# A change to a kernel

A Trainium2 kernel in raw Bass. Each change is traced through the code before it is run; then its result is given, and at the end why.

## The inputs

From the reference program:

~~~python
kernel_name = 'mk_audio_tower_d1_tok_aud1d768_r4_a12a73'
~~~

The reference program's inputs, by name, type and shape:

~~~text
x: float32 [64, 4000]
L0_tok_mel_filters: float32 [40, 51]
L0_tok_dct: float32 [13, 40]
L0_tok_w_proj: float32 [13, 192]
L0_tok_b_proj: float32 [192]
L0_attn_W_lin: float32 [576, 192]
L0_attn_b_lin: float32 [576]
L0_attn_conv_w: float32 [576, 1, 3]
L0_attn_conv_b: float32 [576]
L0_attn_W_out: float32 [192, 192]
L0_attn_b_out: float32 [192]
L0_attn_h_param: float32 [2, 192, 512]
L0_attn_win_b: float32 [1, 192, 1]
L0_attn_alphas: float32 [1, 192, 1]
L0_attn_Bmat: float32 [2, 1, 192, 1]
L0_ffn_ln1_w: float32 [192]
L0_ffn_ln2_w: float32 [192]
L0_ffn_c_attn_w: float32 [576, 192]
L0_ffn_c_proj_w: float32 [192, 192]
L0_ffn_w_g: float32 [8, 192]
L0_ffn_c_fc: float32 [8, 192, 768]
L0_ffn_c_proj_e: float32 [8, 768, 192]
~~~

## The kernel

This version passes the check below. Parts that the changes do not touch are left out, as marked.

~~~python
from contextlib import ExitStack
import concourse.bass as bass
from concourse import mybir
ALU = mybir.AluOpType
ACT = mybir.ActivationFunctionType
AX = mybir.AxisListType
F32 = mybir.dt.float32
F32R = mybir.dt.float32r
BF16 = mybir.dt.bfloat16
U32 = mybir.dt.uint32
B, T, D = 64, 25, 192
STRIP = 32
SB = 4
# ... lines 14 to 19 left out
TOKENS = B * T
FRAME, HOP, BINS, MELS, MFCC = 100, 160, 51, 40, 13
DC = D // 2
# ... lines 23 to 28 left out
HG = 4
NG = HEADS // HG
GK = HG * T
HE = HD + 1
E, TOPK, FF = 8, 2, 4 * D
CAP = TOPK * TOKENS // E
SQ = 4
SR = CAP // SQ
MC = FF // 128
ROW = D + 4
NOWHERE = float(1 << 22)
# ... lines 40 to 42 left out
def constants():
# ... lines 44 to 48 left out
    c["dft"] = np.concatenate([np.cos(ang), -np.sin(ang)], 1) * window[:, None]
# ... lines 50 to 62 left out
    c["ident"] = np.eye(128)
    head_of_row = np.arange(P) // HD % HG
    c["kmask"] = (head_of_row[:, None] == np.repeat(np.arange(HG), T)[None]) * 1.0
# ... lines 66 to 70 left out
    c["expert"] = np.where(alive[:, None], np.tile(np.arange(E), (P, 1)), -1)
    token = np.arange(NT)[:, None] * N + np.arange(SUB)[None] * SB * T
    c["token"] = np.where(alive, batch * T + place, 0)[:, None, None] + token[None]
    c["dead"] = np.where(alive, 0.0, NOWHERE)[:, None]
    return {k: np.ascontiguousarray(v, dtype=np.float32) for k, v in c.items()}
PACKS = {
    "tok": [("dft", FRAME, 2 * BINS), ("melT", 2 * BINS, MELS), ("dct", MFCC, MELS), ("w_proj", MFCC, D),
            ("tokw", MELS + 1, D)],
# ... lines 79 to 85 stand in the diff
def size(dims):
    n = 1
    for d in dims:
        n *= d
    return n
def tower(nc, a, out):
    with ExitStack() as ctx:
        def sb(name, shape, dt=F32):
            return ctx.enter_context(nc.sbuf_tensor(name, shape, dt))
        S = {}
# ... lines 96 to 98 left out
        slots = nc.dram_tensor("slots", [E * CAP, ROW], F32).ap()
        vd = nc.dram_tensor("vd", [NT, SUB, SB, STRIP, HEADS * HE], F32).ap()
        pack, view = {}, {}
        def packed(group):
# ... lines 103 to 105 left out
            for name, rows, *dims in items:
                w = pack[group][0:rows, at_col:at_col + size(dims)]
# ... lines 108 to 110 left out
                elif len(dims) == 3:
                    w = w.rearrange("p (a b c) -> p a b c", a=dims[0], b=dims[1])
                view[name] = w
        packed("lin")
# ... lines 115 to 130 stand in the diff
        fill = sb("fill", [SR, SQ, ROW])
        def two(name, shape, dt=F32):
            x = sb(name, [shape[0], 2] + shape[1:], dt)
            return [x[:, p] for p in range(2)]
# ... lines 135 to 145 left out
        def sb(name, shape, dt=F32):
            return early.enter_context(nc.sbuf_tensor(name, shape, dt))
        frames = sb("frames", [FRAME, NT * N])
        packed("tok")
        packed("hyena")
        dft, melT, dct, wtok, tokw = (view[n] for n in ("dft", "melT", "dct", "w_proj", "tokw"))
        hfil, alph, winb, bmat, times = (view[n] for n in ("hfil", "alph", "winb", "bmat", "time"))
        coef, fwd, inv, wout = (view[n] for n in ("coef", "fwd", "inv", "wout"))
# ... lines 154 to 192 left out
        kx0 = sb("kx0", [128, NB, GK])
        kx1 = sb("kx1", [128, SB, GK])
        vtok = sb("vtok", [P, SUB, HEADS * HE])
        vx_all, vx = every("vx", 2, [GK, NB, HG, NG * HE])
# ... lines 197 to 199 left out
        pT = ring("pT", 1, [GK, SUB, NG * P])
# ... lines 201 to 203 left out
        xl = ring("xl", 3, [P, SUB, ROW])
# ... lines 205 to 211 left out
        oh = ring("oh", 2, [P, SUB, 2, E])
        chosen = ring("chosen", 2, [P, SUB, E], BF16)
        tsum = sb("tsum", [P, E])
        total = ring("total", 2, [P, E], BF16)
        junk = sb("junk", [P, SUB, 2, E])
        slot = ring("slot", 2, [P, SUB, 2])
        over = sb("over", [P, SUB, 2])
        at = sb("at", [P, SUB, 2])
        row0 = sb("row0", [P, SUB, 2])
        atf = sb("atf", [P, SUB, 2])
# ... lines 222 to 236 stand in the diff
        wa = sb("wa", [SR, SQ])
        wb = sb("wb", [SR, SQ])
        wt = two("wt", [SR, SQ])
        tok = two("tok", [SR, SQ], U32)
        acc = ctx.enter_context(nc.psum_tensor("acc", [128, 8, 512], F32))
        PB = [acc[:, n] for n in range(8)]
# ... lines 243 to 249 left out
        py = [acc[:, 4, 0:SUB * D], acc[:, 4, 0:SUB * D]]
# ... lines 251 to 255 left out
        ppT = acc[0:GK, 6:6 + 2, 0:NG * P]
        pyy = acc[:, 4, 0:SUB * HEADS * HE]
        pyT, pao = acc[0:DC, 2], acc[:, 3, 0:SUB * D]
        pxlT, pg, ppos = acc[0:DC, 0], acc[:, 2, 0:SUB * E], acc[:, 3, 0:SUB * E]
        for name in ("in_tok", "in_frames", "in_lin", "in_hyena", "in_ffn", "in_exp0", "in_exp1", "filled", "stored0",
                     "stored1", "scattered0", "scattered1", "scattered2", "in_slots0", "in_slots1", "added", "ones",
                     "zeroed", "cleared", "vd", "vx0", "vx1", "dctw", "tokw", "dec", "decb", "fil", "filT", "nstep", "hb",
                     "hc", "hcoef", "spec", "sq", "mel", "log", "tok", "h0", "bn0", "st0", "ln0", "r0", "u", "uT", "uTs",
                     "z01", "z23", "z4", "c1a", "c1b", "c1c", "c2x", "c2y", "c2z", "c2a", "c2b", "c2c", "xT", "pv", "nmax",
                     "ex", "rsum", "v0", "f0", "f1", "prod0", "prod1", "y0", "y1", "g0", "g1", "v1", "v2", "vT", "vTs", "o",
                     "h1", "bn1", "st1", "ln1", "r1", "vq", "var2", "ln2", "r2", "an", "aT", "aTs", "qk", "v", "qks",
                     "qk2s", "vs", "kx", "s", "smax", "sm", "es", "pT", "pTs", "yy", "rden", "yn", "yT", "yTs", "ao", "h2",
                     "bn2", "st2", "ln3", "r3", "base", "xl", "xlT", "xlTs", "g", "nm0", "nm3", "r12x", "r12", "rstep",
                     "tsum", "route", "ed", "den", "w0", "pos", "junk", "slot", "row0", "over", "at", "atf", "idx", "wfch",
                     "wfcl", "wprh", "wprl", "xeT", "xeTh", "xeTl", "fc", "gelu", "hidl", "pr", "ye", "wfirst", "wab", "wt",
                     "tki"):
            sem(name)
        def need(eng, name, value):
            if value > 0:
                eng.wait_ge(S[name], value)
# ... lines 276 to 283 left out
        def _(sp):
            def load(dst, src, name):
                sp.dma_start(dst, src).then_inc(S[name], 16)
            load(pack["tok"][:], a["tok"], "in_tok")
            load(frames[:, 0:N], a["frames"][:, 0:N], "in_tok")
            load(pack["lin"][:], a["lin"], "in_lin")
            load(pack["hyena"][:], a["hyena"], "in_hyena")
            load(frames[:, N:], a["frames"][:, N:], "in_frames")
            load(pack["ffn"][:], a["ffn"], "in_ffn")
            sp.wait_ge(S["zeroed"], 2)
            for e in range(E):
                sp.dma_start(slots[e * CAP:(e + 1) * CAP, :].rearrange("(q p) c -> p q c", p=SR), fill[:])\
                    .then_inc(S["filled"], 16)
            def weights(e):
# ... lines 298 to 304 stand in the diff
            def vout(i):
                sp.wait_ge(S["vs"], i + 1)
                sp.dma_start(vd[i].rearrange("s b k c -> (b k) s c"), vtok[:]).then_inc(S["vd"], 16)
            def vin(i):
                sp.wait_ge(S["vd"], 16 * (i + 1))
                need(sp, "yy", i - 1)
                if i == 0:
                    sp.wait_ge(S["cleared"], 1)
                src = vd[i].rearrange("s b k c -> k (s b) c")[0:T]
                for h in range(HG):
                    sp.dma_start(vx(i)[h * T:(h + 1) * T, :, h], src[:, :, h * NG * HE:(h + 1) * NG * HE])\
                        .then_inc(S[f"vx{i % 2}"], 16)
            def store(i):
                sp.wait_ge(S["base"], i + 1)
                for s in range(SUB):
                    for b in range(SB):
                        t0 = (i * NB + s * SB + b) * T
                        sp.dma_start(out[t0:t0 + T, :], base(i)[b * STRIP:b * STRIP + T, s])\
# ... lines 323 to 327 left out
            for p in range(3):
                sp.wait_ge(S[f"scattered{p}"], 16 * TOPK * SUB * ((NT + 2 - p) // 3))
            for e in range(E):
                if e >= 2:
# ... lines 332 to 339 stand in the diff
        @block.tensor
        def _(pe):
            mm, tr = pe.matmul, pe.transpose
            pe.wait_ge(S["in_tok"], 16 * 2)
            mm(PB[0][0:MELS, 0:D], dct[:], wtok[:], start=True, stop=True).then_inc(S["dctw"], 1)
            pe.wait_ge(S["ones"], 1)
            pe.wait_ge(S["tokw"], 1)
            def flip(dst, src):
                for s in range(SUB):
                    for k in range(2):
                        last = tr(dst[:, k * W + s * P:k * W + s * P + P], src[:, s, k * DC:(k + 1) * DC], ident[:])
                return last
            def spec(i):
                if i == 1:
                    pe.wait_ge(S["in_frames"], 16)
                mm(pspec, dft[:], frames[:, i * N:(i + 1) * N], start=True, stop=True).then_inc(S["spec"], 1)
            def mel(i):
# ... lines 357 to 359 left out
                need(pe, "h1", i - 3)
                mm(pmel, melT[:], sq(i), start=True, stop=True).then_inc(S["mel"], 1)
            def tok_(i):
                pe.wait_ge(S["log"], i + 1)
                need(pe, "c2a", i - 1)
                need(pe, "aTs", i - 3)
                for s in range(SUB):
                    last = mm(ptok[:, s * D:(s + 1) * D], logmel(i)[0:MELS + 1, s * P:(s + 1) * P], tokw[:],
                              start=True, stop=True)
                last.then_inc(S["tok"], 1)
            def uT_(i):
# ... lines 371 to 373 left out
                need(pe, "ex", i)
                need(pe, "yTs", i - 4)
                flip(puT, u(i)).then_inc(S["uT"], 1)
            def zc(i, dst, c):
                for k in range(2):
                    kk = DC + k
                    last = mm(dst, wlin[0:kk, k, c * 128:c * 128 + ZC[c]], uT(i)[0:kk, k], start=k == 0, stop=k == 1)
# ... lines 381 to 385 left out
            def z23(i):
                need(pe, "qk2s", i - 2)
                zc(i, pz23[:, 0], 2)
                zc(i, pz23[:, 1], 3).then_inc(S["z23"], 1)
            def z4(i):
                need(pe, "pTs", i - 3)
                zc(i, pz4, 4).then_inc(S["z4"], 1)
            def xT(i):
                pe.wait_ge(S["c2b"], i + 1)
                need(pe, "sq", min(i + 4, NT))
                for s in range(SUB):
                    for c in range(3):
                        last = tr(px[:, s, c * 128:(c + 1) * 128], y(i)[:, c, s * P:(s + 1) * P], ident[:])
                last.then_inc(S["xT"], 1)
            def pv_(i):
                pe.wait_ge(S["c2c"], i + 1)
                for s in range(SUB):
                    tr(pv[:, s * D:s * D + 128], y(i)[:, 3, s * P:(s + 1) * P], ident[:])
                    last = tr(pv[:, s * D + 128:(s + 1) * D], y(i)[0:64, 4, s * P:(s + 1) * P], ident[0:64, 0:64])
                last.then_inc(S["pv"], 1)
            def filT():
                pe.wait_ge(S["in_lin"], 16)
                pe.wait_ge(S["fil"], 1)
                for o in range(2):
                    for k in range(2):
                        last = tr(pfilT[:, o * D + k * DC:o * D + (k + 1) * DC], hfil[:, o, k], ident[0:DC, 0:DC])
                last.then_inc(S["filT"], 1)
            def hc():
                pe.wait_ge(S["hb"], 1)
                mm(phc, coef[:], hT[:].rearrange("p o d -> p (o d)"), start=True, stop=True).then_inc(S["hc"], 1)
# ... lines 416 to 470 left out
            def s(i):
# ... lines 472 to 476 left out
                for j in range(SUB):
                    for b in range(SB):
                        for r in range(2):
                            rows, q = slice(64 * r, 64 * r + 64), (b + 2 * r) % SB
# ... lines 481 to 483 left out
                for b in range(SB):
                    for r in range(2):
                        rows, q = slice(64 * r, 64 * r + 64), (b + 2 * r) % SB
# ... lines 487 to 490 left out
            def pT_(i):
                pe.wait_ge(S["es"], i + 1)
                for s in range(SUB):
                    for g in range(NG):
                        last = tr(ppT[:, s, g * P:(g + 1) * P], es(i)[:, s, g * GK:(g + 1) * GK], ident[:])
                last.then_inc(S["pT"], 1)
            def yy(i):
                pe.wait_ge(S["pTs"], i + 1)
                pe.wait_ge(S[f"vx{i % 2}"], 16 * HG * (i // 2 + 1))
                for s in range(SUB):
                    for g in range(NG):
                        for b in range(SB):
# ... lines 503 to 505 left out
                            last = mm(pyy[b * STRIP:(b + 1) * STRIP, c0:c0 + HG * HE].rearrange("p (h e) -> p h e", e=HE),
                                      pT(i)[:, r, j * P + b * STRIP:j * P + (b + 1) * STRIP], rhs, start=True, stop=True)
                last.then_inc(S["yy"], 1)
            def yT_(i):
                need(pe, "ex", min(i + 5, NT))
                pe.wait_ge(S["yn"], i + 1)
                flip(pyT, yn(i)).then_inc(S["yT"], 1)
            def ao(i):
                need(pe, "log", min(i + 8, NT))
                need(pe, "h1", min(i + 4, NT))
                pe.wait_ge(S["yTs"], i + 1)
                need(pe, "slot", i - 1)
                for s in range(SUB):
                    for k in range(2):
                        last = mm(pao[:, s * D:(s + 1) * D], yT(i)[:, k, s * P:(s + 1) * P], wo[:, k],
                                  start=k == 0, stop=k == 1)
                last.then_inc(S["ao"], 1)
            def xlT_(i):
                need(pe, "h0", min(i + 8, NT))
                pe.wait_ge(S["xl"], i + 1)
                flip(pxlT, xl(i)).then_inc(S["xlT"], 1)
            def g(i):
                pe.wait_ge(S["xlTs"], i + 1)
                for s in range(SUB):
                    for k in range(2):
                        last = mm(pg[:, s * E:(s + 1) * E], xlT(i)[:, k, s * P:(s + 1) * P], wgate[:, k],
                                  start=k == 0, stop=k == 1)
                last.then_inc(S["g"], 1)
            def pos(i):
                pe.wait_ge(S["route"], i + 1)
                for s in range(SUB):
                    dst = ppos[:, s * E:(s + 1) * E]
                    last = mm(dst, beforeb[:], chosen(i)[:, s], start=True, stop=i == 0 and s == 0)
                    if s:
                        last = mm(dst, onesb[:], chosen(i)[:, 0], start=False, stop=i == 0)
                    if i:
                        last = mm(dst, onesb[:], total(i - 1), start=False, stop=True)
                last.then_inc(S["pos"], 1)
            for j in range(NT + LANES - 1):
# ... lines 545 to 567 left out
                if j == 4: hc()
                if ok(j - 5): vT_(j - 5)
                if ok(j - 8): yy(j - 8)
                if ok(j - 2): tok_(j - 2)
                if ok(j - 4): xT(j - 4)
# ... lines 573 to 611 stand in the diff
            for e in range(E):
                e_fc(e)
                if e + 1 < E:
                    e_xT(e + 1)
                e_pr(e)
        @block.scalar
        def _(act):
            f = act.activation
            def rstd(n, i, src, dst):
                f(lnv[:, n], src, ACT.Ln, bias=epsc[:, 0:1]).then_inc(S[f"ln{n}"], 1)
                act.wait_ge(S[f"ln{n}"], i + 1)
                f(dst, lnv[:, n], ACT.Exp, scale=-0.5).then_inc(S[f"r{n}"], 1)
# ... lines 624 to 626 left out
            f(tokw[0:MELS, :], PB[0][0:MELS, 0:D], ACT.Copy).then_inc(S["tokw"], 1)
# ... lines 628 to 633 left out
            def h0_(i):
                act.wait_ge(S["tok"], i + 1)
                need(act, "h1", i - 2)
                f(h0(i).rearrange("p s d -> p (s d)"), ptok, ACT.Copy).then_inc(S["h0"], 1)
# ... lines 638 to 640 left out
            def u_(i):
                act.wait_ge(S["nm0"], i + 1)
                for s in range(SUB):
                    last = f(u(i)[:, s], h0(i)[:, s], ACT.Identity, scale=rs0(i)[:, s:s + 1], bias=nm0(i)[:, s:s + 1])
                last.then_inc(S["u"], 1)
            def uTs(i):
# ... lines 647 to 649 left out
                f(uT(i)[0:DC].rearrange("p k (b t) -> p (k b) t", t=T), live(puT), ACT.Copy).then_inc(S["uTs"], 1)
            def conv1(i, src, c):
                return f(live(y(i)[0:ZC[c], c]), dense(src), ACT.Identity, scale=taps[0:ZC[c], c, KW - 1:KW],
# ... lines 653 to 672 left out
            def dec():
                act.wait_ge(S["in_hyena"], 16)
                for k in range(2):
                    last = f(hdec[:, k], times[:], ACT.Exp, scale=alph[:, k:k + 1])
                last.then_inc(S["dec"], 1)
            def vTs(i):
                act.wait_ge(S["vT"], i + 1)
                f(vT(i)[0:DC].rearrange("p k n -> p (k n)"), pvT, ACT.Copy).then_inc(S["vTs"], 1)
# ... lines 681 to 686 left out
            def an_(i):
                act.wait_ge(S["r12"], i + 1)
                for s in range(SUB):
                    last = f(an(i)[:, s], h1(i)[:, s], ACT.Identity, scale=r12(i)[:, s:s + 1], bias=nm12(i)[:, s:s + 1])
                last.then_inc(S["an"], 1)
            def aTs(i):
                act.wait_ge(S["aT"], i + 1)
                f(aT(i).rearrange("p k n -> p (k n)"), paT, ACT.Copy).then_inc(S["aTs"], 1)
            def qks(i):
                act.wait_ge(S["qk"], i + 1)
                f(live(qT(i)[:, 0]), dense(pqk[:, 0:N]), ACT.Copy)
                f(kT0[:], pqk[:, N:2 * N], ACT.Copy).then_inc(S["qks"], 1)
            def qk2s(i):
                for s in range(SUB):
                    rows, cols = slice(64 * s, 64 * s + 64), slice(s * SB * T, (s + 1) * SB * T)
                    f(live(qT(i)[rows, 1, s * P:(s + 1) * P]), dense(pqk2[0:64, cols]), ACT.Copy)
                    last = f(kT1[rows], pqk2[64:128, cols], ACT.Copy)
                last.then_inc(S["qk2s"], 1)
            def vs(i):
                act.wait_ge(S["v"], i + 1)
                need(act, "vd", 16 * i)
                f(vtok[:].rearrange("p s (h e) -> p (s h) e", e=HE)[:, :, 0:HD], pvv.rearrange("p (h d) -> p h d", d=HD), ACT.Copy)\
                    .then_inc(S["vs"], 1)
            def es_(i):
                act.wait_ge(S["sm"], i + 1)
                f(es(i), sc(i).rearrange("p s h k -> p s (h k)"), ACT.Exp, scale=SCALE).then_inc(S["es"], 1)
            def pTs(i):
                act.wait_ge(S["pT"], i + 1)
                f(pT(i), ppT, ACT.Copy).then_inc(S["pTs"], 1)
            def yTs(i):
                act.wait_ge(S["yT"], i + 1)
                f(yT(i).rearrange("p k n -> p (k n)"), pyT, ACT.Copy).then_inc(S["yTs"], 1)
# ... lines 719 to 721 left out
            def xl_(i):
# ... lines 723 to 725 left out
                for s in range(SUB):
                    last = f(xl(i)[:, s, 0:D], h2(i)[:, s], ACT.Identity, scale=rs3(i)[:, s:s + 1], bias=nm3(i)[:, s:s + 1])
                last.then_inc(S["xl"], 1)
            def xlTs(i):
                act.wait_ge(S["xlT"], i + 1)
                f(xlT(i).rearrange("p k n -> p (k n)"), pxlT, ACT.Copy).then_inc(S["xlTs"], 1)
# ... lines 732 to 745 stand in the diff
                if ok(j - 6): qk2s(j - 6)
                if ok(j - 3): c1a(j - 3)
                if ok(j - 5): r2(j - 5)
                if ok(j - 6): qks(j - 6)
# ... lines 750 to 765 left out
                if ok(j - 7): yTs(j - 7)
                if ok(j - 8): xlTs(j - 8)
                if ok(j): log(j)
                if ok(j - 2): uTs(j - 2)
# ... lines 770 to 790 stand in the diff
            def layer_stats(n, i, src, dst):
                for s in range(SUB):
                    last = ve.bn_stats(stat[:, n, s], src[:, s])
                last.then_inc(S[f"bn{n}"], 1)
                ve.wait_ge(S[f"bn{n}"], i + 1)
                for s in range(SUB):
                    last = ve.bn_aggr(dst[:, s], stat[:, n, s])
# ... lines 798 to 806 left out
            def fil():
                ve.wait_ge(S["dec"], 1)
                for k in range(2):
                    last = ts(hdec[:, k], hdec[:, k], winb[:, k:k + 1], None, ALU.add)
                last.then_inc(S["decb"], 1)
                ve.wait_ge(S["decb"], 1)
                tt(hfil[:, 0], hfil[:, 0], hdec[:], ALU.mult)
                tt(hfil[:, 1], hfil[:, 1], hdec[:], ALU.mult).then_inc(S["fil"], 1)
            def norm():
# ... lines 816 to 821 left out
                for o in range(2):
                    last = ts(hT[:, o], src[:, o], hrec[:, o:o + 1], None, ALU.mult)
                last.then_inc(S["nstep"], 1)
                ve.wait_ge(S["nstep"], 3)
                tt(hT[0:1], hT[0:1], bmat[:], ALU.add).then_inc(S["hb"], 1)
# ... lines 827 to 829 left out
            def foldo():
                ve.wait_ge(S["in_lin"], 16)
                ve.wait_ge(S["in_hyena"], 16)
                for k in range(2):
                    last = tt(wout[0:DC, k, k * DC:(k + 1) * DC], wout[0:DC, k, k * DC:(k + 1) * DC], ident[0:DC, 0:DC], ALU.add)
                last
            def folda():
                ve.wait_ge(S["in_ffn"], 16)
                for k in range(2):
                    ts(wqkv[:, k], wqkv[:, k], ln1[:, k:k + 1], None, ALU.mult)
                    last = ts(wgate[:, k], wgate[:, k], ln2[:, k:k + 1], None, ALU.mult)
                last
            def bfs():
# ... lines 843 to 846 left out
                ve.tensor_copy(identb[:], ident[:])
# ... lines 848 to 850 left out
            def taps12(i, chunks, mid, end):
                for src, c in chunks:
                    z, w = dense(src), live(y(i)[0:ZC[c], c])
                    last = stt(w[:, :, 1:], z[:, :, 0:T - 1], taps[0:ZC[c], c, 1:2], w[:, :, 1:], ALU.mult, ALU.add)
                last.then_inc(S[mid], 1)
                ve.wait_ge(S[mid], i + 1)
                for src, c in chunks:
                    z, w = dense(src), live(y(i)[0:ZC[c], c])
                    last = stt(w[:, :, 2:], z[:, :, 0:T - 2], taps[0:ZC[c], c, 0:1], w[:, :, 2:], ALU.mult, ALU.add)
# ... lines 860 to 873 left out
            def v0(i):
                ve.wait_ge(S["pv"], i + 1)
                tt(v(i), pv.rearrange("p (s d) -> p s d", d=D), u(i), ALU.add).then_inc(S["v0"], 1)
# ... lines 877 to 883 left out
            def gated(i, o):
                for s in range(SUB):
                    n = 2 * s + o
                    dst = py[o][:, s * D:(s + 1) * D]
# ... lines 888 to 890 left out
                tt(v(i), py[o].rearrange("p (s d) -> p s d", d=D), v(i), ALU.add).then_inc(S[f"v{o + 1}"], 1)
# ... lines 892 to 906 left out
            def h1_(i):
                ve.wait_ge(S["o"], i + 1)
                need(ve, "base", i - 3)
                tt(h1(i), po.rearrange("p (s d) -> p s d", d=D), h0(i), ALU.add).then_inc(S["h1"], 1)
            def nm0_(i):
                ve.wait_ge(S["r0"], i + 1)
                stt(nm0(i), mv0(i)[:, :, 0], -1.0, rs0(i), ALU.mult, ALU.mult).then_inc(S["nm0"], 1)
            def nm3_(i):
                ve.wait_ge(S["r3"], i + 1)
                stt(nm3(i), mv2(i)[:, :, 0], -1.0, rs3(i), ALU.mult, ALU.mult).then_inc(S["nm3"], 1)
            def r12_(i):
                ve.wait_ge(S["r2"], i + 1)
                tt(r12(i), rs1(i), rs2(i), ALU.mult).then_inc(S["r12x"], 1)
                ve.wait_ge(S["r12x"], i + 1)
                stt(nm12(i), mv1(i)[:, :, 0], -1.0, r12(i), ALU.mult, ALU.mult).then_inc(S["r12"], 1)
# ... lines 922 to 924 left out
            def var2_(i):
                ve.wait_ge(S["r1"], i + 1)
                tt(vq[:], mv1(i)[:, :, 1], rs1(i), ALU.mult).then_inc(S["vq"], 1)
                ve.wait_ge(S["vq"], i + 1)
                tt(var2(i), vq[:], rs1(i), ALU.mult).then_inc(S["var2"], 1)
            def sm(i):
# ... lines 931 to 934 left out
                tt(sc(i), src, smax[:][:, :, :, None].broadcast_to([P, SUB, HEADS, T]), ALU.subtract).then_inc(S["sm"], 1)
            def yn_(i):
# ... lines 937 to 940 left out
                tt(yn(i).rearrange("p s (g h d) -> p (s g) h d", g=NG, h=HG), src[:, :, :, 0:HD],
                   rden[:][:, :, :, None].broadcast_to([P, SUB * NG, HG, HD]), ALU.mult).then_inc(S["yn"], 1)
            def h2_(i):
                ve.wait_ge(S["ao"], i + 1)
                tt(h2(i), pao.rearrange("p (s d) -> p s d", d=D), xp(i), ALU.add).then_inc(S["h2"], 1)
# ... lines 946 to 948 left out
            def route(i):
                ve.wait_ge(S["g"], i + 1)
                need(ve, "idx", i - 1)
                for s in range(SUB):
                    last = ve.max(top[:, s], pg[:, s * E:(s + 1) * E])
                last.then_inc(S["rstep"], 1)
                ve.wait_ge(S["rstep"], 5 * i + 1)
                for s in range(SUB):
                    last = ve.max_index(topi[:, s], top[:, s], pg[:, s * E:(s + 1) * E])
                last.then_inc(S["rstep"], 1)
                tt(diff(i), top[:, :, 1], top[:, :, 0], ALU.subtract)
# ... lines 960 to 962 left out
                tt(oh(i), expert[:, None, None, :].broadcast_to([P, SUB, 2, E]), ef(i)[:, :, :, None].broadcast_to([P, SUB, 2, E]),
                   ALU.is_equal).then_inc(S["rstep"], 1)
                ve.wait_ge(S["rstep"], 5 * i + 4)
                tt(chosen(i), oh(i)[:, :, 0], oh(i)[:, :, 1], ALU.add).then_inc(S["rstep"], 1)
                ve.wait_ge(S["rstep"], 5 * i + 5)
                if i == 0:
                    tt(total(0), chosen(0)[:, 0], chosen(0)[:, 1], ALU.add).then_inc(S["route"], 1)
                else:
                    tt(tsum[:], chosen(i)[:, 0], chosen(i)[:, 1], ALU.add).then_inc(S["tsum"], 1)
                    ve.wait_ge(S["tsum"], i)
                    tt(total(i), total(i - 1), tsum[:], ALU.add).then_inc(S["route"], 1)
            def w(i):
                ve.wait_ge(S["ed"], i + 1)
                ts(den[:], ed(i), 1.0, None, ALU.add).then_inc(S["den"], 1)
# ... lines 977 to 979 left out
                tt(xl(i)[:, :, D + 3], ed(i), xl(i)[:, :, D + 2], ALU.mult)
            def slot_(i):
                ve.wait_ge(S["pos"], i + 1)
                src = ppos.rearrange("p (s e) -> p s e", e=E)[:, :, None, :].broadcast_to([P, SUB, 2, E])
# ... lines 984 to 998 stand in the diff
                if ok(j - 4): v1(j - 4)
                if j == 3: fil()
                if ok(j - 2): st0(j - 2)
                if ok(j - 8): st2(j - 8)
# ... lines 1003 to 1021 left out
                if ok(j - 4): h1_(j - 4)
                if j == 2: foldo()
                if j == 3: coefs()
                if ok(j - 3): prod0(j - 3)
                if ok(j - 4): st1(j - 4)
# ... lines 1027 to 1066 stand in the diff
        def _(pool):
            ts, tt = pool.tensor_scalar, pool.tensor_tensor
            pool.memset(y_all[:], 0.0)
            pool.memset(qT_all[:], 0.0)
            pool.memset(vtok[:], 1.0)
            pool.memset(onesb[:], 1.0)
            pool.memset(vx_all[:], 0.0).then_inc(S["cleared"], 1)
            def xp_(i):
                pool.wait_ge(S["r1"], i + 1)
                need(pool, "h2", i - 2)
                for s in range(SUB):
                    last = ts(xp(i)[:, s], h1(i)[:, s], mv1(i)[:, s, 0:1], rs1(i)[:, s:s + 1], ALU.subtract, ALU.mult)
                last
            def kx_(i):
# ... lines 1081 to 1083 left out
                for dst, src, n in ((kx0, kT0, NB), (kx1, kT1, SB)):
                    src = dense(src[:])[:, :, None, :].broadcast_to([128, n, HG, T])
                    msk = kmask.rearrange("p (h k) -> p h k", k=T)[:, None].broadcast_to([128, n, HG, T])
                    last = tt(dst[:].rearrange("p b (h k) -> p b h k", k=T), src, msk, ALU.mult)
                last.then_inc(S["kx"], 1)
            def base_(i):
# ... lines 1090 to 1092 left out
                tt(base(i), h2(i), h1(i), ALU.add).then_inc(S["base"], 1)
            def idx(i):
# ... lines 1095 to 1097 left out
                ts(row0[:], ef(i), float(CAP), dead[:, 0:1], ALU.mult, ALU.add).then_inc(S["row0"], 1)
                ts(over[:], slot(i), float(CAP), NOWHERE, ALU.is_ge, ALU.mult).then_inc(S["over"], 1)
                pool.wait_ge(S["row0"], i + 1)
                tt(at[:], row0[:], slot(i), ALU.add).then_inc(S["at"], 1)
                pool.wait_ge(S["over"], i + 1)
                pool.wait_ge(S["at"], i + 1)
                tt(atf[:], at[:], over[:], ALU.add).then_inc(S["atf"], 1)
                pool.wait_ge(S["atf"], i + 1)
                pool.tensor_copy(atu(i), atf[:]).then_inc(S["idx"], 1)
            def scat(i):
                pool.wait_ge(S["idx"], i + 1)
                if i == 0:
                    pool.wait_ge(S["filled"], 16 * E)
                for s in range(SUB):
                    for k in range(TOPK):
                        pool.indirect_dma_start(
                            slots, bass.IndirectOffsetOnAxis(ap=atu(i)[:, s, k:k + 1], axis=0),
                            xl(i)[:, s], None, bounds_check=E * CAP - 1, oob_is_err=False)\
# ... lines 1116 to 1124 left out
            for e in range(E):
                if e:
                    pool.wait_ge(S["added"], 16 * SQ * e)
                for q in range(SQ):
                    pool.wait_ge(S["ye"], SQ * e + q + 1)
                    pool.indirect_dma_start(
                        out, bass.IndirectOffsetOnAxis(ap=tok[e % 2][:, q:q + 1], axis=0),
                        ye[e % 2][:, q], None, bounds_check=TOKENS - 1, oob_is_err=False,
                        compute_op=ALU.add).then_inc(S["added"], 16)
def layout(x, i):
# ... lines 1135 to 1138 left out
    fr = np.stack([x[:, n * HOP:n * HOP + FRAME] for n in range(T)], 1)
    o["frames"] = fr.reshape(TOKENS, FRAME).T
    mel = d["L0_tok_mel_filters"].T
    o["melT"] = np.concatenate([mel, mel], 0)
# ... lines 1143 to 1145 left out
    o["tokw"] = np.concatenate([np.zeros((MELS, D), b.dtype), b], 0)
    def chunks(w, extra=None):
        w = w.reshape(2, DC, -1).transpose(1, 0, 2)
        if extra is not None:
            w = np.concatenate([w, np.broadcast_to(extra, (1, 2, w.shape[2]))], 0)
        return w
    o["wlin"] = chunks(d["L0_attn_W_lin"].T, d["L0_attn_b_lin"])
    pad = lambda w: np.concatenate([w, np.zeros((5 * 128 - 3 * D,) + w.shape[1:], w.dtype)], 0)
    o["taps"] = pad(d["L0_attn_conv_w"][:, 0]).reshape(5, 128, KW).transpose(1, 0, 2)
    o["tapb"] = pad(d["L0_attn_conv_b"]).reshape(5, 128).T
    o["hfil"] = d["L0_attn_h_param"][:, :, :T].reshape(2, 2, DC, T).transpose(2, 0, 1, 3)
    o["alph"] = d["L0_attn_alphas"].reshape(2, DC).T
    o["winb"] = d["L0_attn_win_b"].reshape(2, DC).T
    o["bmat"] = d["L0_attn_Bmat"].reshape(1, 2, D)
# ... lines 1160 to 1165 stand in the diff
    o["wo"] = chunks(d["L0_ffn_c_proj_w"].T)
    o["wgate"] = chunks(d["L0_ffn_w_g"].T)
    o["c_fc"] = d["L0_ffn_c_fc"]
    o["c_proj_e"] = d["L0_ffn_c_proj_e"]
    return o
def packs(o):
    import numpy as np
    for group, items in PACKS.items():
        cols = []
        for name, rows, *dims in items:
            w = np.zeros((128, size(dims)), np.float32)
            w[:rows] = np.asarray(o.pop(name)).reshape(rows, -1)
            cols.append(w)
        o[group] = np.concatenate(cols, 1)
# ... lines 1180 to 1194 left out
~~~

## The check

Each version is built for the chip and then run in the instruction-level simulator with its race detector on. The run must end, and the outputs must be finite and agree with the reference within bounds. A version can fail by a data race, a semaphore race, a deadlock, NaN or inf, wrong values, a read of memory that it has not written, or a refusal by the build. The simulator fills memory that was never written with NaN and refuses most reads of bytes that still belong to an earlier tile.

## Change 1, to the kernel above

~~~diff
--- before.py
+++ after.py
@@ -79,7 +79,7 @@
     "lin": [("ident", 128, 128), ("wlin", DC + 1, 2, 3 * D), ("taps", 128, 5, KW), ("tapb", 128, 5)],
     "hyena": [("hfil", DC, 2, 2, T), ("alph", DC, 2), ("winb", DC, 2), ("bmat", 1, 2, D), ("time", DC, T),
               ("coef", T, FR), ("fwd", P, FR), ("inv", FR, STRIP), ("wout", DC + 1, 2, D)],
-    "ffn": [("ln1", DC, 2), ("ln2", DC, 2), ("wqkv", DC, 2, 3 * D), ("wo", DC, 2, D), ("kmask", 128, GK),
+    "ffn": [("ln1", DC, 2), ("ln2", DC, 2), ("ln2x", 128, 2), ("wqkv", DC, 2, 3 * D), ("wo", DC, 2, D), ("kmask", 128, GK),
             ("causal", P, HEADS * T), ("before", P, P), ("expert", P, E), ("token", P, NT, SUB), ("dead", P, 1),
             ("wgate", DC, 2, E)],
 }
@@ -115,16 +115,17 @@
         packed("ffn")
         ident, wlin, taps, tapb = (view[n] for n in ("ident", "wlin", "taps", "tapb"))
         ln1, ln2, wqkv, wo, kmask = (view[n] for n in ("ln1", "ln2", "wqkv", "wo", "kmask"))
+        ln2x = view["ln2x"]
         causal, before, expert, token = (view[n] for n in ("causal", "before", "expert", "token"))
         dead, wgate = view["dead"], view["wgate"]
         identb = sb("identb", [128, 128], BF16)
         causalb = sb("causalb", [P, HEADS * T], BF16)
         beforeb = sb("beforeb", [P, P], BF16)
         onesb = sb("onesb", [P, P], BF16)
-        wfc = sb("wfc", [DC, 2, 2, FF])
+        wfc = sb("wfc", [128, 2, 2, FF])
         wpr = sb("wpr", [128, 2, MC, D])
-        wfch = [sb("wfch0", [DC, 2, FF], F32R)]
-        wfcl = [sb("wfcl0", [DC, 2, FF], F32R)]
+        wfch = [sb("wfch0", [128, 2, FF], F32R)]
+        wfcl = [sb("wfcl0", [128, 2, FF], F32R)]
         wprh = [sb("wprh0", [128, MC, D], F32R)]
         wprl = [sb("wprl0", [128, MC, D], F32R)]
         epsc = sb("epsc", [128, 2])
@@ -222,15 +223,15 @@
         atu = ring("atu", 3, [P, SUB, 2], U32)
         early.close()
         sb = late
-        wfch.append(sb("wfch1", [DC, 2, FF], F32R))
-        wfcl.append(sb("wfcl1", [DC, 2, FF], F32R))
+        wfch.append(sb("wfch1", [128, 2, FF], F32R))
+        wfcl.append(sb("wfcl1", [128, 2, FF], F32R))
         wprh.append(sb("wprh1", [128, MC, D], F32R))
         wprl.append(sb("wprl1", [128, MC, D], F32R))
         hidh = sb("hidh", [128, MC, CAP], F32R)
         hidl = sb("hidl", [128, MC, CAP], F32R)
-        xe = two("xe", [SR, SQ, ROW])
-        xeTh = sb("xeTh", [DC, 2, CAP], F32R)
-        xeTl = sb("xeTl", [DC, 2, CAP], F32R)
+        xe = two("xe", [SR, SQ, 64 + ROW])
+        xeTh = sb("xeTh", [128, 2, CAP], F32R)
+        xeTl = sb("xeTl", [128, 2, CAP], F32R)
         gelu = two("gelu", [128, CAP])
         ye = two("ye", [SR, SQ, D])
         first = sb("first", [SR, SQ])
@@ -298,7 +299,9 @@
                 if e >= 2:
                     sp.wait_ge(S["wfcl"], e - 1)
                     sp.wait_ge(S["wprl"], e - 1)
-                load(wfc[:, e % 2], a["c_fc"][e].rearrange("(k p) f -> p k f", p=DC), f"in_exp{e % 2}")
+                load(wfc[:, e % 2, 0], a["c_fc"][e][0:128], f"in_exp{e % 2}")
+                for r in range(2):
+                    load(wfc[64 * r:64 * r + 64, e % 2, 1], a["c_fc"][e][128:D], f"in_exp{e % 2}")
                 load(wpr[:, e % 2], a["c_proj_e"][e].rearrange("(m p) d -> p m d", p=128), f"in_exp{e % 2}")
             weights(0)
             weights(1)
@@ -332,8 +335,9 @@
                     sp.wait_ge(S["wt"], e - 1)
                     sp.wait_ge(S["xeT"], 2 * (e - 1))
                     sp.wait_ge(S["tki"], e - 1)
-                sp.dma_start(xe[e % 2], slots[e * CAP:(e + 1) * CAP, :].rearrange("(q p) c -> p q c", p=SR))\
-                    .then_inc(S[f"in_slots{e % 2}"], 16)
+                rows = slots[e * CAP:(e + 1) * CAP, :].rearrange("(q p) c -> p q c", p=SR)
+                load(xe[e % 2][:, :, 0:D], rows[:, :, 0:D], f"in_slots{e % 2}")
+                load(xe[e % 2][:, :, D:], rows[:, :, 128:], f"in_slots{e % 2}")
                 if 1 <= e < E - 1:
                     weights(e + 1)
             sp.wait_ge(S["added"], 16 * SQ * E)
@@ -573,39 +577,49 @@
                 if ok(j - 10): pos(j - 10)
             def e_xT(e):
                 need(pe, "xeTl", 2 * e)
-                pe.wait_ge(S[f"in_slots{e % 2}"], 16 * (e // 2 + 1))
-                for k in range(2):
-                    for q in range(SQ):
-                        last = tr(PB[k][0:DC, q * SR:(q + 1) * SR], xe[e % 2][:, q, k * DC:(k + 1) * DC],
-                                  ident[0:SR, 0:SR])
-                    last.then_inc(S["xeT"], 1)
+                pe.wait_ge(S[f"in_slots{e % 2}"], 32 * (e // 2 + 1))
+                for q in range(SQ):
+                    last = tr(PB[0][:, q * SR:(q + 1) * SR], xe[e % 2][:, q, 0:128], ident[0:SR, 0:SR])
+                last.then_inc(S["xeT"], 1)
+                for q in range(SQ):
+                    last = tr(PB[1][:, q * SR:(q + 1) * SR], xe[e % 2][:, q, 128:256], ident[0:SR, 0:SR])
+                last.then_inc(S["xeT"], 1)
             def e_fc(e):
                 pe.wait_ge(S["wfcl"], e + 1)
-                for m in range(MC):
-                    n = e * MC + m
-                    need(pe, "gelu", n - 3)
-                    ms = slice(m * 128, (m + 1) * 128)
-                    for k in range(2):
+                wh, wl = wfch[e % 2], wfcl[e % 2]
+                for pair in range(MC // 2):
+                    for r in range(2):
+                        m = 2 * pair + r
+                        n = e * MC + m
+                        need(pe, "gelu", n - 3)
+                        ms = slice(m * 128, (m + 1) * 128)
                         dst = PB[2 + n % 4][:, 0:CAP]
                         if m == 0:
-                            pe.wait_ge(S["xeTl"], 2 * e + k + 1)
-                        mm(dst, wfch[e % 2][:, k, ms], xeTh[:, k], start=k == 0, stop=False)
-                        mm(dst, wfch[e % 2][:, k, ms], xeTl[:, k], start=False, stop=False)
-                        last = mm(dst, wfcl[e % 2][:, k, ms], xeTh[:, k], start=False, stop=k == 1)
-                    last.then_inc(S["fc"], 1)
+                            pe.wait_ge(S["xeTl"], 2 * e + 1)
+                        mm(dst, wh[:, 0, ms], xeTh[:, 0], start=True, stop=False)
+                        mm(dst, wh[:, 0, ms], xeTl[:, 0], start=False, stop=False)
+                        mm(dst, wl[:, 0, ms], xeTh[:, 0], start=False, stop=False)
+                        if m == 0:
+                            pe.wait_ge(S["xeTl"], 2 * e + 2)
+                        mm(dst, wh[:, 1, ms], xeTh[:, 1], start=False, stop=False)
+                    for r, x in ((0, xeTh), (1, xeTl)):
+                        m = 2 * pair + r
+                        rows = slice(64 * r, 64 * r + 64)
+                        mm(PB[2 + (e * MC + m) % 4][:, 0:CAP], wl[rows, 1, m * 128:(m + 1) * 128], x[rows, 1],
+                           start=False, stop=True).then_inc(S["fc"], 1)
             def e_pr(e):
                 pe.wait_ge(S["wprl"], e + 1)
-                for q in range(SQ):
-                    if q % 2 == 0:
-                        need(pe, "ye", SQ * (e - 1) + q + 2)
-                    dst = PB[6 + q // 2][0:SR, (q % 2) * D:(q % 2 + 1) * D]
-                    qs = slice(q * SR, (q + 1) * SR)
+                for bank in range(2):
+                    need(pe, "ye", SQ * (e - 1) + 2 * bank + 2)
                     for m in range(MC):
-                        if q == 0:
+                        if bank == 0:
                             pe.wait_ge(S["hidl"], e * MC + m + 1)
-                        mm(dst, hidh[:, m, qs], wprh[e % 2][:, m], start=m == 0, stop=False)
-                        mm(dst, hidh[:, m, qs], wprl[e % 2][:, m], start=False, stop=False)
-                        last = mm(dst, hidl[:, m, qs], wprh[e % 2][:, m], start=False, stop=m == MC - 1)
+                        for h in range(2):
+                            qs = slice((2 * bank + h) * SR, (2 * bank + h + 1) * SR)
+                            dst = PB[6 + bank][0:SR, h * D:(h + 1) * D]
+                            mm(dst, hidh[:, m, qs], wprh[e % 2][:, m], start=m == 0 and h == 0, stop=False)
+                            mm(dst, hidh[:, m, qs], wprl[e % 2][:, m], start=False, stop=False)
+                            last = mm(dst, hidl[:, m, qs], wprh[e % 2][:, m], start=False, stop=m == MC - 1 and h == 1)
                     last.then_inc(S["pr"], 1)
             pe.wait_ge(S["slot"], NT)
             e_xT(0)
@@ -732,14 +746,16 @@
             def ed_(i):
                 act.wait_ge(S["route"], i + 1)
                 f(ed(i), diff(i), ACT.Exp).then_inc(S["ed"], 1)
-            def e_wh(e):
-                act.wait_ge(S[f"in_exp{e % 2}"], 16 * 2 * (e // 2 + 1))
+            def e_wfh(e):
+                act.wait_ge(S[f"in_exp{e % 2}"], 16 * 4 * (e // 2 + 1))
                 need(act, "fc", MC * (e - 1))
                 f(wfch[e % 2][:], wfc[:, e % 2], ACT.Copy).then_inc(S["wfch"], 1)
-                need(act, "pr", SQ * (e - 1))
+            def e_wph(e):
+                need(act, "pr", 2 * (e - 1))
                 f(wprh[e % 2][:], wpr[:, e % 2], ACT.Copy).then_inc(S["wprh"], 1)
             def wh0():
-                e_wh(0)
+                e_wfh(0)
+                e_wph(0)
             for j in range(NT + LANES - 1):
                 if ok(j - 7): es_(j - 7)
                 if ok(j - 5): r1(j - 5)
@@ -770,21 +786,26 @@
                 if j == 17: wh0()
             def e_xTh(e):
                 need(act, "fc", MC * e)
-                for k in range(2):
-                    act.wait_ge(S["xeT"], 2 * e + k + 1)
-                    f(xeTh[:, k], PB[k][0:DC, 0:CAP], ACT.Copy, scale=ln2[:, k:k + 1]).then_inc(S["xeTh"], 1)
+                act.wait_ge(S["xeT"], 2 * e + 1)
+                f(xeTh[:, 0], PB[0][:, 0:CAP], ACT.Copy, scale=ln2x[:, 0:1]).then_inc(S["xeTh"], 1)
+                act.wait_ge(S["xeT"], 2 * e + 2)
+                for rows, x in ((slice(64, 128), xeTl), (slice(0, 64), xeTh)):
+                    last = f(x[rows, 1], PB[1][rows, 0:CAP], ACT.Copy, scale=ln2x[rows, 1:2])
+                last.then_inc(S["xeTh"], 1)
             e_xTh(0)
             for e in range(E):
-                if e < E - 1: e_wh(e + 1)
+                if e + 1 < E: e_wfh(e + 1)
                 for m in range(MC):
                     n = e * MC + m
                     act.wait_ge(S["fc"], n + 1)
                     if m == 0:
-                        need(act, "pr", SQ * e)
+                        need(act, "pr", 2 * e)
                     f(hidh[:, m], PB[2 + n % 4][:, 0:CAP], ACT.Gelu)
                     need(act, "hidl", n - 1)
                     f(gelu[n % 2], PB[2 + n % 4][:, 0:CAP], ACT.Gelu).then_inc(S["gelu"], 1)
-                if e + 1 < E: e_xTh(e + 1)
+                if e + 1 < E:
+                    e_xTh(e + 1)
+                    e_wph(e + 1)
         @block.vector
         def _(ve):
             tt, ts, stt = ve.tensor_tensor, ve.tensor_scalar, ve.scalar_tensor_tensor
@@ -984,15 +1005,17 @@
                 tt(junk[:], src, oh(i), ALU.mult).then_inc(S["junk"], 1)
                 ve.wait_ge(S["junk"], i + 1)
                 ve.tensor_reduce(slot(i), junk[:], AX.X, ALU.add).then_inc(S["slot"], 1)
-            def e_wl(e):
+            def e_wfl(e):
                 ve.wait_ge(S["wfch"], e + 1)
                 need(ve, "fc", MC * (e - 1))
                 tt(wfcl[e % 2][:], wfc[:, e % 2], wfch[e % 2][:].bitcast(F32), ALU.subtract).then_inc(S["wfcl"], 1)
+            def e_wpl(e):
                 ve.wait_ge(S["wprh"], e + 1)
-                need(ve, "pr", SQ * (e - 1))
+                need(ve, "pr", 2 * (e - 1))
                 tt(wprl[e % 2][:], wpr[:, e % 2], wprh[e % 2][:].bitcast(F32), ALU.subtract).then_inc(S["wprl"], 1)
             def wl0():
-                e_wl(0)
+                e_wfl(0)
+                e_wpl(0)
             for j in range(NT + LANES - 1):
                 if ok(j - 8): h2_(j - 8)
                 if ok(j - 4): rsum_(j - 4)
@@ -1027,40 +1050,43 @@
                 if j == 17: wl0()
             def e_xTl(e):
                 need(ve, "fc", MC * e)
-                for k in range(2):
-                    ve.wait_ge(S["xeTh"], 2 * e + k + 1)
-                    stt(xeTl[:, k], PB[k][0:DC, 0:CAP], ln2[:, k:k + 1], xeTh[:, k].bitcast(F32),
-                               ALU.mult, ALU.subtract).then_inc(S["xeTl"], 1)
+                ve.wait_ge(S["xeTh"], 2 * e + 1)
+                stt(xeTl[:, 0], PB[0][:, 0:CAP], ln2x[:, 0:1], xeTh[:, 0].bitcast(F32), ALU.mult, ALU.subtract)\
+                    .then_inc(S["xeTl"], 1)
+                ve.wait_ge(S["xeTh"], 2 * e + 2)
+                stt(xeTh[64:128, 1], PB[1][64:128, 0:CAP], ln2x[64:128, 1:2], xeTl[64:128, 1].bitcast(F32),
+                    ALU.mult, ALU.subtract).then_inc(S["xeTl"], 1)
             def e_meta(e):
-                x = xe[e % 2]
-                ve.wait_ge(S[f"in_slots{e % 2}"], 16 * (e // 2 + 1))
+                x, M = xe[e % 2], D + 64
+                ve.wait_ge(S[f"in_slots{e % 2}"], 32 * (e // 2 + 1))
                 if e >= 2:
                     ve.wait_ge(S["added"], 16 * SQ * (e - 1))
-                ve.tensor_copy(tok[e % 2], x[:, :, D]).then_inc(S["tki"], 1)
-                ts(first[:], x[:, :, D + 1], float(e), None, ALU.is_equal).then_inc(S["wfirst"], 1)
+                ve.tensor_copy(tok[e % 2], x[:, :, M]).then_inc(S["tki"], 1)
+                ts(first[:], x[:, :, M + 1], float(e), None, ALU.is_equal).then_inc(S["wfirst"], 1)
                 ve.wait_ge(S["wfirst"], e + 1)
-                tt(wa[:], first[:], x[:, :, D + 2], ALU.mult)
-                stt(wb[:], first[:], 0.0, x[:, :, D + 3], ALU.is_equal, ALU.mult).then_inc(S["wab"], 1)
+                tt(wa[:], first[:], x[:, :, M + 2], ALU.mult)
+                stt(wb[:], first[:], 0.0, x[:, :, M + 3], ALU.is_equal, ALU.mult).then_inc(S["wab"], 1)
                 ve.wait_ge(S["wab"], e + 1)
                 tt(wt[e % 2], wa[:], wb[:], ALU.add).then_inc(S["wt"], 1)
             e_xTl(0)
             e_meta(0)
             for e in range(E):
-                if e < E - 1: e_wl(e + 1)
+                if e + 1 < E: e_wfl(e + 1)
                 for m in range(MC):
                     n = e * MC + m
                     ve.wait_ge(S["gelu"], n + 1)
                     if m == 0:
-                        need(ve, "pr", SQ * e)
+                        need(ve, "pr", 2 * e)
                     tt(hidl[:, m], gelu[n % 2], hidh[:, m].bitcast(F32), ALU.subtract).then_inc(S["hidl"], 1)
                 if e + 1 < E:
                     e_xTl(e + 1)
                     e_meta(e + 1)
+                    e_wpl(e + 1)
                 ve.wait_ge(S["wt"], e + 1)
                 if e >= 2:
                     ve.wait_ge(S["added"], 16 * SQ * (e - 1))
                 for q in range(SQ):
-                    ve.wait_ge(S["pr"], SQ * e + q // 2 * 2 + 2)
+                    ve.wait_ge(S["pr"], 2 * e + q // 2 + 1)
                     ts(ye[e % 2][:, q], PB[6 + q // 2][0:SR, (q % 2) * D:(q % 2 + 1) * D], wt[e % 2][:, q:q + 1],
                        None, ALU.mult).then_inc(S["ye"], 1)
         @block.gpsimd
@@ -1160,6 +1186,8 @@
     o["wout"] = chunks(d["L0_attn_W_out"].T, d["L0_attn_b_out"])
     o["ln1"] = d["L0_ffn_ln1_w"].reshape(2, DC).T
     o["ln2"] = d["L0_ffn_ln2_w"].reshape(2, DC).T
+    ln2 = d["L0_ffn_ln2_w"]
+    o["ln2x"] = np.stack([ln2[:128], np.concatenate([ln2[128:], ln2[128:]])], 1)
     q, k, v = np.split(d["L0_ffn_c_attn_w"].T, 3, 1)
     v = v.reshape(D, NG, HG, HD).transpose(0, 2, 1, 3).reshape(D, D)
     o["wqkv"] = chunks(np.concatenate([q[:, :128], k[:, :128], q[:, 128:], k[:, 128:], v], 1))
~~~

### Trace

1. Hunks in order.
 - PACKS: new `ln2x`, 128 by 2, in group "ffn".
 - Buffers: `wfc`, `wfch*`, `wfcl*`, `xeTh`, `xeTl` grow from 96 to 128 partitions; `xe` rows grow from 196 to 260 words.
 - SP: `weights` issues four loads on `in_exp`; the slot load becomes two on `in_slots`.
 - PE: `e_xT` splits features 128+64, with the 64 doubled; `e_fc` works on pairs of m in banks 2..5; `e_pr` interleaves two column groups per bank in banks 6 and 7, with `pr` twice per expert.
 - ACT: `e_wh` splits into `e_wfh` and `e_wph`; `e_xTh` is rewritten.
 - DVE: `e_wl` splits; `e_xTl`, `e_meta` and the `ye` wait change.
 - Host: `o["ln2x"]`.

2. Constants: CAP = 2·1600/8 = 400, SR = 100, FF = 768, MC = 6, ROW = 196. Host `ln2x` stacks ln2[:128] and ln2[128:] twice, giving [128, 2]. `packs` pops it with rows 128 and 2 columns. The existing "ffn" load fills it, and `e_xT(0)` waits `slot` ≥ NT, a chain that depends on the folded `wgate` and so on `in_ffn`. ACT's first read, behind `xeT`, is ordered.

3. Do the slot columns land correctly? `xe[:, :, 0:D]` takes columns 0..191. `xe[:, :, D:]` is 260−192 = 68 wide, and `rows[:, :, 128:]` is 196−128 = 68. Columns 192..255 are therefore features 128..191 again, and 256..259 the metadata; `M = D + 64` = 256 agrees. The transpose of 128:256 yields features 128..191 on partitions 0..63 and again on 64..127. It writes 400 fp32 columns, within one bank.

4. `in_slots`: two loads give 32 per use. e=0 waits 32, e=2 waits 64, e=7 waits 32·4 = 128 on parity 1. The reload for e=2 waits `wt` ≥ 1, `xeT` ≥ 2 and `tki` ≥ 1, so both consumers have passed their wait and read the buffer. `xeT` still rises by two per expert.

5. `in_exp`: 1+2+1 loads = 64 per use, and `e_wfh` waits 64·(e//2+1). All 128 rows of plane 0 and both 64-row halves of plane 1 are written, so the full-width Copy and subtract read no unwritten byte. `e_wph` has no `in_exp` wait of its own, but it follows `e_wfh` of the same expert on ACT. Reload of parity 0 for e=2 waits `wfcl` ≥ 1 and `wprl` ≥ 1, closing reuse.

6. Algebra of plane 1. ACT writes hi to `xeTl[64:128,1]` and to `xeTh[0:64,1]`; DVE writes `xeTh[64:128,1]` = x − hi = lo. `mm(dst, wh[:, 1, ms], xeTh[:, 1])` sums Wh·hi + Wh·lo, since both weight halves are identical. Then r=0 adds `wl[0:64]`·`xeTh[0:64]` = Wl·hi, and r=1 adds `wl[64:128]`·`xeTl[64:128]` = Wl·hi. `xeTl[0:64,1]` is never written; is it read? The only plane-1 use of `xeTl` on PE takes rows 64..127, and DVE reads the same rows. Not read.

7. Order around it. PE waits `xeTl` ≥ 2e+1 before plane 0 and ≥ 2e+2 before plane 1. DVE's second `stt` waits `xeTh` ≥ 2e+2, whose increment is on the later of two ACT copies; the Trainium skill's PSUM page states ScalarE queues are strict FIFO, and the increment fires at completion. ACT now writes `xeTl`, formerly DVE's alone: its `need(act, "fc", MC * e)` follows PE's wait on `xeTl` ≥ 2e, hence the previous DVE read and write. Operands start at partitions 0 or 64 together; the `stt` has one PSUM input and SBUF operands all at 64.

8. Banks 0 and 1: next `e_xT` waits `xeTl` ≥ 2e, after both readers. ACT reads bank 1 while DVE may read bank 0; on one bank DVE waits for ACT. Rows 96..127 of these banks are new to this stage, but `slot` ≥ NT precedes the first transpose, and the stage's earlier results feed that chain.

9. `e_fc`, e=0. Pair 0: n=0,1 into banks 2,3. Pair 1: n=2,3 in banks 4,5. Pair 2: n=4 needs `gelu` ≥ 1, n=5 needs ≥ 2, served by `fc` from pair 0. For e=7, pair 2 n=47 needs ≥ 44, so n=43, which used bank 5 before, is read. No cycle: an awaited `gelu` belongs to an earlier pair. The half-row matmuls could run together on different row tiles; the Trainium skill's PSUM page warns of different row tiles on one bank. Here r=0 and r=1 target adjacent n, so different banks, and a full-row matmul into the same bank shares rows with each. `start=True` occurs once per bank, `stop` last.

10. `e_pr` leaves two column groups open in one bank. Is the second overwritten or added to stale sums? Bank 6, m=0, h=0 carries `start=True`, clearing the whole bank over ⌈100/32⌉ = 4 quadrants. h=1 writes columns 192..383 with clear bits, so its first write overwrites; later ones add. No second start clears h=0. The PSUM page names exactly this idiom with disjoint columns. The single stop arrives at m=5, h=1, and `pr` is attached to it.

11. `pr` values: e=0 gives 1,2; e=7 gives 15,16. DVE waits 2e + q//2 + 1: q=0,1 → 2e+1, q=2,3 → 2e+2. Bank reuse needs `ye` ≥ 4(e−1)+2 or +4: matches the readers of that bank. `hidh` and `hidl` reuse needs `pr` ≥ 2e. For `wprh`, `e_wph(e+1)` needs 2e, which is the end of expert e−1, same parity. `e_pr` waits `hidl` per m at bank 0, covering bank 1.

12. Deadlock with the moved copies. DVE iteration e: `e_wfl(e+1)` needs `wfch(e+1)` and `fc` 6e; then hidl; then `e_xTl(e+1)` needs PE's `e_xT(e+1)`, issued before `e_pr(e)`; then `e_wpl(e+1)` needs `wprh(e+1)`, needing `pr` 2e from `e_pr(e−1)`, already demanded at this iteration's start. `e_pr(e)` needs `wprl` ≥ e+1 from iteration e−1. SP's `weights(e+1)` needs `wprl` ≥ e, produced at iteration e−2, before `xe(e+1)` is wanted. For e=1 it needs 1, from `wl0`. No cycle.

13. Late buffers alias early ones; `xe` grows 2·4·64·4 = 2048 bytes and shifts those after it. SP loads `xe` after every scatter; the other late writes follow `e_xT(0)`. The early layout and the store waits are in omitted lines, so no collision is shown.

14. Nothing printed fails. The riskiest new access is the unstarted h=1 group in bank 6, closed by `start=m == 0 and h == 0`. Next is the ACT write to `xeTl`, closed by `need(act, "fc", MC * e)`. Residual doubt lies in shifted aliasing under omitted lines. The forecast is a pass.

Verdict before the run: it passes the check (chance of passing: 84 in 100).

### Result

The version passed the check. It also gave the right result on a Trainium2 chip.

## Why change 1 passed

A near version failed with a semaphore race:

~~~text
SemaphoreRace: PE (I-1754) waits for semaphore $113 s_in_slots0 >= 16, which can be met by SP (I-213) (incremented it to 16) and also by SP (I-214) (incremented it to 32): on hardware the wait may pass after either.
~~~

From that version to this one:

~~~diff
--- before.py
+++ after.py
@@ -578,5 +578,5 @@
             def e_xT(e):
                 need(pe, "xeTl", 2 * e)
-                pe.wait_ge(S[f"in_slots{e % 2}"], 16 * (e // 2 + 1))
+                pe.wait_ge(S[f"in_slots{e % 2}"], 32 * (e // 2 + 1))
                 for q in range(SQ):
                     last = tr(PB[0][:, q * SR:(q + 1) * SR], xe[e % 2][:, q, 0:128], ident[0:SR, 0:SR])
~~~

It holds because the wait counts both loads. SP now fills `xe` for each expert with two `load` calls on `in_slots`, for `xe[e % 2][:, :, 0:D]` and `xe[e % 2][:, :, D:]`, and each adds 16. PE waits `32 * (e // 2 + 1)`: 32 for e=0, 64 for e=2, 128 for e=7 on the other semaphore. `e_meta` has the same count. The next reload on a parity waits for `xeT`, `wt` and `tki`, so increments of two experts do not mix.

The near version left `16 * (e // 2 + 1)` in `e_xT`. For e=0 that is 16, and the message says so: PE I-1754 waits for `s_in_slots0` >= 16, which I-213 (to 16) and I-214 (to 32) can both meet. The ids fit the two SP loads of expert 0. The wait then does not prove that both loads landed, yet the second transpose reads `xe[e % 2][:, q, 128:256]`, whose columns 192..255 come from the second load.

The rule comes from the message. The Trainium skill's DMA page supports it: two DMAs in flight on one semaphore can fill a partial count between them, and only the full count means that the data landed. A stale read by the near version on a chip is likely, not run.

The trace in hindsight. The forecast was right. Step 4 decided it: two loads give 32 per use, with 32, 64 and 128 as waits, and the reload held by `xeT`, `wt` and `tki`. The near version breaks exactly there, although step 14 ranked the unstarted h=1 group as the riskiest access. The result settles the doubts about the PSUM column groups, the swapped hi and lo halves in `xeTh` and `xeTl`, and the order of the moved `e_wph` and `e_wpl`, on the simulator and, for the values, on the chip. Step 13 rested on left-out lines for the shifted late buffers, and step 8 only sketched the chain behind `slot` for the new rows of banks 0 and 1; the pass found no fault in either.

To carry over. When one DMA load is split into two on the same semaphore, and the second load's increment is ordered neither after the first's nor after the wait, recount every wait on it, on each engine: a wait that is to show that both loads landed must ask for the sum of both increments per use, since a partial count can be met by either load.
